# A change to a kernel

A Trainium2 kernel in Tile for eight cores. Each change is traced through the code before it is run; then its result is given, and at the end why.

## The inputs

From the reference program:

~~~python
kernel_name = 'mk_seq_postln_d1_jaxref_r8_450cb3'
_drawn_inputs = setup_float32
def setup_float32(seed: int=0):
    np.random.seed(seed)
    _w = jnp.asarray
    def _L0_attn_setup():
        import jax, jax.numpy as jnp
        import numpy as np
        import math
        EMBED_DIM = 128
        NUM_HEADS = 16
        HEAD_DIM = EMBED_DIM // NUM_HEADS
        key = jax.random.key(0)
        ks = jax.random.split(key, 5)
        B, S, D = (2, 256, EMBED_DIM)
        s = 1.0 / math.sqrt(D)
        x = jax.random.normal(ks[0], (B, S, D), dtype=jnp.float32)
        W_qkv = jax.random.normal(ks[1], (3 * D, D), dtype=jnp.float32) * s
        b_qkv = jax.random.normal(ks[2], (3 * D,), dtype=jnp.float32) * 0.01
        W_out = jax.random.normal(ks[3], (D, D), dtype=jnp.float32) * s
        b_out = jax.random.normal(ks[4], (D,), dtype=jnp.float32) * 0.01
        return {'x': x, 'W_qkv': W_qkv, 'b_qkv': b_qkv, 'W_out': W_out, 'b_out': b_out}
    _L0_attn_in = _L0_attn_setup()
    def _L0_ffn_setup():
        import jax, jax.numpy as jnp
        import numpy as np
        TOP_K = 8
        key = jax.random.key(0)
        ks = jax.random.split(key, 6)
        B, S, D, F, E = (2, 128, 128, 64, 64)
        x = jax.random.normal(ks[0], (B, S, D), dtype=jnp.float32)
        centroids = jax.random.normal(ks[1], (E, D), dtype=jnp.float32) * 0.05
        expert_biases = jnp.zeros((E,), dtype=jnp.float32)
        Ws_up = jax.random.normal(ks[2], (D, F), dtype=jnp.float32) / np.sqrt(D)
        Ws_down = jax.random.normal(ks[3], (F, D), dtype=jnp.float32) / np.sqrt(F)
        W_up = jax.random.normal(ks[4], (E, D, F), dtype=jnp.float32) / np.sqrt(D)
        W_down = jax.random.normal(ks[5], (E, F, D), dtype=jnp.float32) / np.sqrt(F)
        return {'x': x, 'centroids': centroids, 'expert_biases': expert_biases, 'Ws_up': Ws_up, 'Ws_down': Ws_down, 'W_up': W_up, 'W_down': W_down}
    _L0_ffn_in = _L0_ffn_setup()
    _d = {'L0_attn_x': _L0_attn_in['x'], 'L0_attn_W_qkv': _L0_attn_in['W_qkv'], 'L0_attn_b_qkv': _L0_attn_in['b_qkv'], 'L0_attn_W_out': _L0_attn_in['W_out'], 'L0_attn_b_out': _L0_attn_in['b_out'], 'L0_ffn_centroids': _L0_ffn_in['centroids'], 'L0_ffn_expert_biases': _L0_ffn_in['expert_biases'], 'L0_ffn_Ws_up': _L0_ffn_in['Ws_up'], 'L0_ffn_Ws_down': _L0_ffn_in['Ws_down'], 'L0_ffn_W_up': _L0_ffn_in['W_up'], 'L0_ffn_W_down': _L0_ffn_in['W_down']}
    _x0 = _d['L0_attn_x']
    _d['L0_attn_x'] = jax.random.normal(jax.random.fold_in(jax.random.key(0), 1), (4, 1024, 128), dtype=_x0.dtype)
    del _x0
    return _d
def setup_float32(seed=0):
    import zlib
    import numpy as np
    out = dict(_drawn_inputs(seed))
    spreads = {'L0_ffn_expert_biases': (0.0, 0.1)}
    factors = {}
    for name, (base, spread) in spreads.items():
        noise = np.random.default_rng([zlib.crc32(name.encode()), seed]).standard_normal(out[name].shape)
        drawn = base * np.exp(spread * noise) if base else spread * noise
        out[name] = jnp.asarray(drawn.astype(out[name].dtype))
    for name, factor in factors.items():
        out[name] = (out[name] * factor).astype(out[name].dtype)
    return out
def setup_inputs():
    return {k: jnp.asarray(v).astype(jnp.bfloat16) for k, v in setup_float32(0).items()}
~~~

## The kernel

This version passes the check below.

~~~python
from itertools import chain
import numpy as np
import ml_dtypes
import concourse.bass as bass
import concourse.tile as tile
from concourse import mybir
from concourse.masks import make_identity
BF = mybir.dt.bfloat16
F32 = mybir.dt.float32
ACTF = mybir.ActivationFunctionType
ALU = mybir.AluOpType
AX = mybir.AxisListType
ET = mybir.EngineType
S = 1024
H = 16
E = 64
NQ = 512
GROUPS = [(0, 256), (256, 128), (384, 128)]
NA = 384
DIST = [1e9] * H
KD = 12
KF = 25
DIAG_SHIFT = 48.0
RT8 = float(np.sqrt(8.0))
def input_shard_spec():
    return {"L0_attn_x": (("core_a", "core_b"), None, None)}
def _bf(a):
    return np.asarray(a, dtype=np.float32).astype(ml_dtypes.bfloat16)
def _tables():
    slopes = 2.0 ** (-0.5 * np.arange(H))
    ct = np.zeros((128, 3, 4), np.float32)
    tabs = np.zeros((128, S + NQ), np.float32)
    u = np.arange(S)
    halves = (((u // 128) * 128).astype(np.float32), (u % 128).astype(np.float32))
    k = np.arange(128)
    d = np.abs(k[:, None] - k[None, :])
    mask = np.zeros((128, H, 128), np.float32)
    for h in range(H):
        t, g = divmod(h, 4)
        b = 32 * g
        v = slopes[h] * np.sqrt(8.0)
        shift = float(_bf(v * DIAG_SHIFT))
        mask[:, h, :] = np.exp(shift / np.sqrt(8.0) - slopes[h] * d)
        pieces = []
        for _ in range(3):
            p = float(_bf(v))
            pieces.append(p)
            v -= p
        ct[b + 8:b + 11, 0, t] = 1.0
        ct[b + 11, 0, t] = shift
        ct[b + 24, 0, t] = shift
        for w, sg in ((1, 1.0), (2, -1.0)):
            ct[b + 11, w, t] = -1.0
            ct[b + 24, w, t] = 1.0
        for i, p in enumerate(pieces):
            for j in range(2):
                ct[b + 18 + 2 * i + j, 0, t] = p
                tabs[b + 12 + 2 * i + j, :S] = halves[j]
                tabs[b + 18 + 2 * i + j, S:] = -halves[j][:NQ]
                for w, sg in ((1, 1.0), (2, -1.0)):
                    ct[b + 12 + 2 * i + j, w, t] = sg * p
    pt = np.zeros((8, 128, 256), np.float32)
    for core in range(8):
        if core % 2 == 0:
            pt[core, :, :128] = np.eye(128)
        else:
            pt[core, :, 128:] = np.eye(128)[:, ::-1]
    return ct, _bf(tabs), _bf(mask), _bf(pt)
def _segments(q0, q1, hp):
    segs = []
    dist = max(DIST[hp], DIST[hp + 1])
    for kb in range(8):
        a = max(q0, int(max(-1e6, 128 * kb - dist)))
        b = min(q1, int(min(1e6, 128 * kb + 128 + dist)))
        if a >= b:
            continue
        cuts = sorted({a, b} | {x for x in (128 * kb, 128 * kb + 128) if a < x < b})
        for p, q in zip(cuts, cuts[1:]):
            kind = "m" if q <= 128 * kb else ("p" if p >= 128 * kb + 128 else "d")
            segs.append((kb, p, q, kind))
    return segs
def _units(segs, width=512):
    units, cur, used = [], [], 0
    for kb, a, b, kind in segs:
        while a < b:
            n = min(width - used, b - a)
            if n > 0:
                cur.append((kb, a, a + n, kind, used))
                used += n
                a += n
            if used == width:
                units.append((cur, used))
                cur, used = [], 0
    if cur:
        units.append((cur, used))
    return units
def kernel(tc, ins, outs):
    nc = tc.nc
    ct_np, tabs_np, mask_np, pt_np = _tables()
    ct_d = nc.inline_tensor(ct_np, name="ct_tab")
    tabs_d = nc.inline_tensor(tabs_np, name="tabs_tab")
    mask_d = nc.inline_tensor(mask_np.reshape(128, H * 128), name="mask_tab")
    pt_d = nc.inline_tensor(pt_np, name="pt_tab")
    x = ins["L0_attn_x"]
    out = outs[0]
    pid = nc.sync.partition_id()
    cw_d = nc.dram_tensor("cw_scratch", [2, 32, NA], BF)
    with (
        tc.sbuf_pool(name="const", bufs=1) as cst,
        tc.sbuf_pool(name="work", bufs=2) as wk,
        tc.psum_pool(name="psS", bufs=3) as psS,
        tc.psum_pool(name="psO", bufs=1) as psO,
        tc.psum_pool(name="psM", bufs=1) as psM,
    ):
        def st(shape, dt, name):
            return cst.tile(shape, dt, name=name)
        xs = st([128, 8, 128], BF, "xs")
        pt = st([128, 256], BF, "pt")
        wq = st([128, 3, 128], BF, "wq")
        idb = st([128, 128], BF, "idb")
        ctab = st([128, 3, 4], F32, "ctab")
        tabs = st([128, S + NQ], BF, "tabs")
        bcol = st([128, 2], BF, "bcol")
        idpad = st([128, 4, 128], BF, "idpad")
        mask = st([128, H, 128], BF, "mask")
        wo = st([128, 128], BF, "wo")
        bvc = st([128, 1], BF, "bvc")
        boutb = st([128, 128], BF, "boutb")
        cen = st([64, 128], BF, "cen")
        ebias = st([128, E], BF, "ebias")
        wsu = st([128, 64], BF, "wsu")
        wsd = st([64, 128], BF, "wsd")
        wu = st([128, E, 64], BF, "wu")
        wd = st([128, 32, 128], BF, "wd")
        bq = ins["L0_attn_b_qkv"]
        make_identity(nc, idb[:])
        nc.scalar.dma_start(out=wq[:], in_=ins["L0_attn_W_qkv"].rearrange("(a p) d -> p a d", p=128))
        nc.scalar.dma_start(out=xs[:, 0:4, :], in_=x[0, 0:512].rearrange("(b p) d -> p b d", p=128))
        nc.sync.dma_start(out=pt[:], in_=pt_d[bass.ds(pid, 1)].rearrange("o p f -> (o p) f"))
        nc.scalar.dma_start(out=xs[:, 4:8, :], in_=x[0, 512:1024].rearrange("(b p) d -> p b d", p=128))
        nc.sync.dma_start(out=bcol[:], in_=bq[0:256].rearrange("(a c) -> c a", a=2))
        nc.scalar.dma_start(out=ctab[:], in_=ct_d[:, :, :])
        nc.sync.dma_start(out=tabs[:], in_=tabs_d[:, :])
        nc.sync.dma_start(out=mask[:], in_=mask_d[:, :].rearrange("p (h q) -> p h q", h=H))
        nc.sync.dma_start(out=wo[:], in_=ins["L0_attn_W_out"][:, :])
        nc.sync.dma_start(out=bvc[:], in_=bq[256:384].rearrange("(d o) -> d o", o=1))
        nc.sync.dma_start(out=boutb[:], in_=ins["L0_attn_b_out"].rearrange("(o d) -> o d", o=1).partition_broadcast(128))
        nc.sync.dma_start(out=cen[:], in_=ins["L0_ffn_centroids"][:, :])
        nc.sync.dma_start(
            out=ebias[:], in_=ins["L0_ffn_expert_biases"].rearrange("(o e) -> o e", o=1).partition_broadcast(128)
        )
        nc.sync.dma_start(out=wsu[:], in_=ins["L0_ffn_Ws_up"][:, :])
        nc.sync.dma_start(out=wsd[:], in_=ins["L0_ffn_Ws_down"][:, :])
        nc.sync.dma_start(out=wu[:], in_=ins["L0_ffn_W_up"].rearrange("e d f -> d e f"))
        nc.sync.dma_start(out=wd[:], in_=ins["L0_ffn_W_down"].rearrange("(i two) f d -> (two f) i d", two=2))
        wpad = st([128, 2, 4, 128], BF, "wpad")
        nc.vector.memset(wpad[:], 0.0)
        nc.vector.memset(idpad[:], 0.0)
        nc.vector.tensor_copy(
            idpad[:].rearrange("p t (g m) -> p (t g) m", m=32)[:, :, 0:8], idb[:].rearrange("p (h m) -> p h m", m=8)
        )
        vaug = st([128, 8, H, 32], BF, "vaug")
        nc.gpsimd.memset(vaug[:, 0:4], 1.0)
        nc.gpsimd.memset(vaug[:, 4:8], 1.0)
        nhalf = st([128, 4], F32, "nhalf")
        nc.gpsimd.memset(nhalf[:], -0.5)
        warm = st([1, 8], F32, "warm")
        nc.vector.memset(warm[:], 0.0)
        idf = st([128, 128], F32, "idf")
        pf = st([128, 128], F32, "pf")
        cvec = st([128, 3, 4], F32, "cvec")
        xT = st([128, S], BF, "xT")
        qT = st([128, 2, 4, NQ], BF, "qT")
        kT = st([128, 4, S], BF, "kT")
        wvo = st([128, 2, 128], BF, "wvo")
        x1 = st([128, 4, 128], F32, "x1")
        x1T = st([128, NQ], F32, "x1T")
        x1b = st([128, NQ], BF, "x1b")
        cwT = st([64, NQ], BF, "cwT")
        res = st([128, 4, 128], BF, "res")
        sel = st([64, E, 64], BF, "sel")
        cenT = st([128, 64], F32, "cenT")
        biasb = st([128, 128], F32, "biasb")
        cwb = st([128, 32, NA], BF, "cwb")
        osb = [st([128, 4, n], F32, f"osb{g}") for g, (_, n) in enumerate(GROUPS)]
        def s_tile(name):
            return psS.tile([128, 2, 512], F32, name=name, tag="S")
        sus = []
        for g, (c0, n) in enumerate(GROUPS):
            for t in range(4):
                ua = _units(_segments(c0, c0 + n, 4 * t))
                ub = _units(_segments(c0, c0 + n, 4 * t + 2))
                m = max(len(ua), len(ub))
                for i in range(m):
                    sus.append((g, t, [u[i] if i < len(u) else None for u in (ua, ub)], i == 0, i == m - 1))
        first = {}
        lastu = {}
        for i, (g, t, us, _, _) in enumerate(sus):
            for hh in range(2):
                if us[hh] is not None:
                    lastu[(g, t, hh)] = i
        def scores(i):
            g, t, us, _, _ = sus[i]
            tiles = []
            work = [[], []]
            for hh in range(2):
                if us[hh] is None:
                    tiles.append(None)
                    continue
                sp = s_tile("sp")
                tiles.append(sp)
                for kb, a, b, kind, off in us[hh][0]:
                    for e in range(2):
                        work[hh].append((sp[:, e, off:off + b - a], 32 * (2 * hh + e), kb, a, b, kind))
            for j in range(0, max(len(w) for w in work), 2):
                for hh in range(2):
                    for o, r0, kb, a, b, kind in work[hh][j:j + 2]:
                        kk = KD if kind == "d" else KF
                        nc.tensor.matmul(
                            o, lhsT=kT[r0:r0 + kk, t, kb * 128:(kb + 1) * 128],
                            rhs=qT[r0:r0 + kk, 1 if kind == "m" else 0, t, a:b],
                            start=True, stop=True,
                        )
            return tiles
        def exps(i, tiles):
            g, t, us, _, _ = sus[i]
            ps = []
            for hh in range(2):
                if us[hh] is None:
                    ps.append(None)
                    continue
                unit, used = us[hh]
                p = wk.tile([128, 2, 512], BF, name="p", tag="p", bufs=6)
                nc.scalar.activation(p[:, :, 0:used], tiles[hh][:, :, 0:used], ACTF.Exp, scale=float(1.0 / RT8))
                ps.append(p)
            return ps
        def masks(i, ps):
            g, t, us, _, _ = sus[i]
            for hh in range(2):
                if us[hh] is None:
                    continue
                hp = 4 * t + 2 * hh
                p = ps[hh]
                for kb, a, b, kind, off in us[hh][0]:
                    if kind == "d":
                        m0 = a - 128 * kb
                        nc.vector.tensor_mul(
                            p[:, :, off:off + b - a], p[:, :, off:off + b - a], mask[:, hp:hp + 2, m0:m0 + b - a]
                        )
        oacc = {}
        def pvs(i, ps):
            g, t, us, fst, lst = sus[i]
            c0, n = GROUPS[g]
            if fst:
                oacc[0] = psO.tile([128, n], F32, name="o", tag="O")
            o = oacc[0]
            work = [[], []]
            for hh in range(2):
                if us[hh] is None:
                    continue
                merged = []
                for kb, a, b, kind, off in us[hh][0]:
                    if merged and merged[-1][0] == kb and merged[-1][2] == a:
                        merged[-1][2] = b
                    else:
                        merged.append([kb, a, b, off])
                for mi, (kb, a, b, off) in enumerate(merged):
                    last = lastu[(g, t, hh)] == i and mi == len(merged) - 1
                    for e in range(2):
                        work[hh].append((kb, a, b, off, 2 * hh + e, e, last))
            for j in range(0, max(len(w) for w in work), 2):
                for hh in range(2):
                    for kb, a, b, off, gi, e, last in work[hh][j:j + 2]:
                        key = (g, t, gi)
                        nc.tensor.matmul(
                            o[32 * gi:32 * gi + 32, a - c0:b - c0],
                            lhsT=vaug[:, kb, 4 * t + gi, :], rhs=ps[hh][:, e, off:off + b - a],
                            start=key not in first, stop=last, skip_group_check=True,
                            tile_position=(0, 32 * gi),
                        )
                        first[key] = True
            if lst:
                nc.vector.tensor_copy(osb[g][:, t, :], o[:])
        with tc.manual_schedule(engines={ET.PE, ET.Activation, ET.DVE}):
            nc.scalar.activation(warm[:], warm[:], ACTF.Exp)
            wT = psM.tile([128, 3, 128], BF, name="wT", tag="M")
            for a in range(3):
                nc.tensor.transpose(wT[:, a, :], wq[:, a, :], idb[:])
            for a in range(2):
                nc.vector.tensor_copy(
                    wpad[:, a].rearrange("p t (g m) -> p (t g) m", m=32)[:, :, 0:8],
                    wT[:, a, :].rearrange("p (h m) -> p h m", m=8),
                )
            nc.scalar.copy(wvo[:, 0, :], wT[:, 2, :])
            xps = []
            for half in range(2):
                xp = s_tile("xp")[:, 0, :]
                xps.append(xp)
                for j in range(4):
                    b = half * 4 + j
                    o = xp[:, j * 128:(j + 1) * 128]
                    nc.tensor.matmul(o, lhsT=xs[:, b, :], rhs=pt[:, 0:128], start=True, stop=False)
                    nc.tensor.matmul(o, lhsT=xs[:, 7 - b, :], rhs=pt[:, 128:256], start=False, stop=True)
                if half == 0:
                    nc.vector.tensor_copy(xT[:, 0:256], xps[0][:, 0:256])
                    nc.vector.tensor_copy(xT[:, 256:512], xps[0][:, 256:512])
                    bp = psO.tile([128, 4, 2], F32, name="bp", tag="O")
                    for t in range(4):
                        nc.tensor.matmul(bp[:, t, :], lhsT=idpad[:, t, :], rhs=bcol[:], start=True, stop=True)
                    for w, a in ((0, 1), (1, 0), (2, 0)):
                        nc.vector.tensor_add(cvec[:, w, :], ctab[:, w, :], bp[:, :, a])
                    k0 = s_tile("k0")
                    for c in (0, 256):
                        nc.tensor.matmul(k0[:, 0, c:c + 256], lhsT=wpad[:, 1, 0, :], rhs=xT[:, c:c + 256], start=True, stop=True)
                        nc.tensor.matmul(k0[:, 1, c:c + 256], lhsT=wpad[:, 0, 0, :], rhs=xT[:, c:c + 256], start=True, stop=True)
            nc.scalar.copy(xT[:, 512:1024], xps[1])
            def evac_k(t, ps, c0, a, b):
                nc.vector.scalar_tensor_tensor(
                    kT[:, t, c0 + a:c0 + b], ps[:, a:b], cvec[:, 0, t:t + 1], tabs[:, c0 + a:c0 + b], op0=ALU.add, op1=ALU.add
                )
            def proj_k(t, c0, ps):
                nc.tensor.matmul(ps, lhsT=wpad[:, 1, t, :], rhs=xT[:, c0:c0 + 512], start=True, stop=True)
                evac_k(t, ps, c0, 0, 512)
            def evac_q(t, ps, w, a, b):
                nc.vector.scalar_tensor_tensor(
                    qT[:, w, t, a:b], ps[:, a:b], cvec[:, 1 + w, t:t + 1], tabs[:, S + a:S + b],
                    op0=ALU.add, op1=ALU.add if w == 0 else ALU.subtract,
                )
            def proj_v(half, ps):
                for j in range(4):
                    kb = half * 4 + j
                    nc.tensor.matmul(
                        ps[:, j * 128:(j + 1) * 128], lhsT=xT[:, kb * 128:(kb + 1) * 128], rhs=wvo[:, 0, :], start=True, stop=True
                    )
                nc.vector.tensor_copy(
                    vaug[:, half * 4:half * 4 + 4, :, 0:8], ps.rearrange("p (b h m) -> p b h m", b=4, m=8)
                )
            q0 = k0[:, 1, :]
            evac_k(0, k0[:, 0, :], 0, 0, 256)
            for w in range(2):
                evac_q(0, q0, w, 0, 256)
            tiles = scores(0)
            evac_k(0, k0[:, 0, :], 0, 256, 512)
            m1 = psM.tile([128, 512], F32, name="m1", tag="M")
            proj_v(0, m1[:])
            for w in range(2):
                evac_q(0, q0, w, 256, 512)
            def fill_setup():
                ps = psM.tile([128, 512], F32, name="f", tag="M")
                proj_k(0, 512, ps[:])
                yield
                ps = psM.tile([128, 512], F32, name="f", tag="M")
                proj_v(1, ps[:])
                yield
                for t in range(1, 4):
                    ps = psM.tile([128, 512], F32, name="f", tag="M")
                    proj_k(t, 0, ps[:])
                    yield
                    ps = psM.tile([128, 512], F32, name="f", tag="M")
                    nc.tensor.matmul(ps[:], lhsT=wpad[:, 0, t, :], rhs=xT[:, 0:512], start=True, stop=True)
                    for w in range(2):
                        evac_q(t, ps[:], w, 0, 512)
                    yield
                    ps = psM.tile([128, 512], F32, name="f", tag="M")
                    proj_k(t, 512, ps[:])
                    yield
                nc.vector.tensor_copy(idf[:], idb[:])
                nc.vector.tensor_add(pf[:], pt[:, 0:128], pt[:, 128:256])
                nc.gpsimd.tensor_copy(sel[:], idb[0:64, 0:64].unsqueeze(2).broadcast_to([64, E, 64]))
                ps = psM.tile([128, 128], BF, name="f", tag="M")
                nc.tensor.transpose(ps[:], wo[:], idb[:])
                nc.vector.tensor_copy(wvo[:, 1, :], ps[:])
                bvr = wk.tile([128, 128], BF, name="bvr", tag="bvr")
                nc.vector.tensor_copy(bvr[:], bvc[:].broadcast_to([128, 128]))
                yield
                ps = psM.tile([128, 128], F32, name="f", tag="M")
                nc.tensor.matmul(ps[:], lhsT=bvr[:], rhs=wvo[:, 1, :], start=True, stop=True)
                nc.vector.tensor_add(biasb[:], ps[:], boutb[:])
                yield
                ps = psM.tile([128, 64], BF, name="f", tag="M")
                nc.tensor.transpose(ps[:], cen[:], idb[0:64, 0:64])
                nc.vector.tensor_copy(cenT[:], ps[:])
                yield
            def fill_post(g):
                c0, n = GROUPS[g]
                nt = n // 128
                j0 = c0 // 128
                ats = []
                for j in range(nt):
                    ot = psM.tile([128, 4, 128], F32, name="ot", tag="M")
                    for t in range(4):
                        nc.tensor.transpose(ot[:, t, :], osb[g][:, t, j * 128:(j + 1) * 128], idf[:])
                    ov = ot[:].rearrange("p t (g m) -> p (t g) m", m=32)
                    rden = wk.tile([128, H, 1], F32, name="rden", tag="rden")
                    nc.vector.reciprocal(rden[:], ov[:, :, 8:9])
                    at = wk.tile([128, H, 8], BF, name="at", tag="at")
                    nc.vector.tensor_mul(at[:], ov[:, :, 0:8], rden[:].broadcast_to([128, H, 8]))
                    ats.append(at)
                    yield
                aT = psM.tile([128, nt, 128], BF, name="aT", tag="M")
                for j in range(nt):
                    nc.tensor.transpose(aT[:, j, :], ats[j][:].rearrange("p h m -> p (h m)"), idb[:])
                attT = wk.tile([128, nt, 128], BF, name="attT", tag="attT")
                nc.vector.tensor_copy(attT[:], aT[:])
                yield
                z = psM.tile([128, nt, 128], F32, name="z", tag="M")
                for j in range(nt):
                    jj = j0 + j
                    nc.tensor.matmul(z[:, j, :], lhsT=pt[:, 0:128], rhs=xs[:, jj, :], start=True, stop=False)
                    nc.tensor.matmul(z[:, j, :], lhsT=pt[:, 128:256], rhs=xs[:, 7 - jj, :], start=False, stop=False)
                    nc.tensor.matmul(z[:, j, :], lhsT=attT[:, j, :], rhs=wvo[:, 1, :], start=False, stop=True)
                zsb = wk.tile([128, nt, 128], F32, name="zsb", tag="zsb")
                nc.vector.tensor_add(zsb[:], z[:], biasb[:].unsqueeze(1).broadcast_to([128, nt, 128]))
                yield
                stats = wk.tile([128, nt, 6], F32, name="stats", tag="stats")
                mv = wk.tile([128, nt, 2], F32, name="mv", tag="mv")
                for j in range(nt):
                    nc.vector.bn_stats(stats[:, j, :], zsb[:, j, :])
                    nc.vector.bn_aggr(mv[:, j, :], stats[:, j, :])
                rstd = rstd_of(mv, nt)
                for j in range(nt):
                    nc.vector.tensor_scalar(
                        x1[:, j0 + j, :], zsb[:, j, :], mv[:, j, 0:1], rstd[:, j:j + 1], op0=ALU.subtract, op1=ALU.mult
                    )
                yield
                xt = psM.tile([128, nt, 128], F32, name="xt", tag="M")
                for j in range(nt):
                    nc.tensor.transpose(xt[:, j, :], x1[:, j0 + j, :], pf[:])
                nc.vector.tensor_copy(x1T[:, c0:c0 + n], xt[:].rearrange("p j q -> p (j q)"))
                nc.vector.tensor_copy(x1b[:, c0:c0 + n], x1T[:, c0:c0 + n])
                yield
                af = psM.tile([128, nt, E], F32, name="af", tag="M")
                for j in range(nt):
                    nc.tensor.matmul(
                        af[:, j, :], lhsT=x1T[:, c0 + j * 128:c0 + (j + 1) * 128], rhs=cenT[:], start=True, stop=True
                    )
                bi = wk.tile([128, nt, E], F32, name="bi", tag="bi")
                nc.vector.tensor_add(bi[:], af[:], ebias[:].unsqueeze(1).broadcast_to([128, nt, E]))
                top = wk.tile([128, nt, 8], F32, name="top", tag="top")
                rep = wk.tile([128, nt, E], F32, name="rep", tag="rep")
                for j in range(nt):
                    nc.vector.max(top[:, j, :], bi[:, j, :])
                    nc.vector.match_replace(
                        out=rep[:, j, :], in_to_replace=top[:, j, :], in_values=bi[:, j, :], imm_value=-3.0e38
                    )
                msk = wk.tile([128, nt, E], F32, name="msk", tag="msk")
                nc.vector.tensor_tensor(msk[:], rep[:], bi[:], op=ALU.not_equal)
                yield
                sg = wk.tile([128, nt, E], F32, name="sg", tag="sg")
                nc.scalar.activation(sg[:], af[:], ACTF.Tanh, scale=0.5)
                w2 = wk.tile([128, nt, E], F32, name="w2", tag="w2")
                nc.vector.tensor_scalar(sg[:], sg[:], 0.5, 0.5, op0=ALU.mult, op1=ALU.add)
                nc.vector.tensor_mul(w2[:], sg[:], msk[:])
                sm = wk.tile([128, nt, 1], F32, name="sm", tag="sm")
                nc.vector.tensor_reduce(sm[:], w2[:], axis=AX.X, op=ALU.add)
                nc.vector.tensor_scalar(sm[:], sm[:], 1e-8, None, op0=ALU.add)
                nc.vector.reciprocal(sm[:], sm[:])
                cw = wk.tile([128, nt, E], BF, name="cw", tag="cw")
                nc.vector.tensor_mul(cw[:], w2[:], sm[:].broadcast_to([128, nt, E]))
                yield
                cT = psM.tile([64, nt, 128], BF, name="cT", tag="M")
                for j in range(nt):
                    nc.tensor.transpose(cT[:, j, :], cw[:, j, :], idb[:])
                nc.vector.tensor_copy(cwT[:, c0:c0 + n], cT[:].rearrange("p j q -> p (j q)"))
                if g < len(GROUPS) - 1:
                    nc.sync.dma_start(
                        out=cw_d[:, :, c0:c0 + n].rearrange("two i n -> i two n"), in_=cwT[:, c0:c0 + n]
                    )
                if g == len(GROUPS) - 2:
                    for c in range(4):
                        for e2 in range(2):
                            nc.sync.dma_start(
                                out=cwb[64 * e2:64 * e2 + 64, 8 * c:8 * c + 8].rearrange("p i n -> p (i n)"),
                                in_=cw_d[e2, 8 * c:8 * c + 8].rearrange("i n -> (i n)").unsqueeze(0).partition_broadcast(64),
                            )
                yield
            def rstd_of(mv, nt):
                vpe = wk.tile([128, nt], F32, name="vpe", tag="vpe")
                nc.vector.tensor_scalar(vpe[:], mv[:, :, 1], 1e-5, None, op0=ALU.add)
                rstd = wk.tile([128, nt], F32, name="rstd", tag="rstd")
                nc.gpsimd.tensor_tensor(rstd[:], vpe[:], nhalf[:, 0:nt], op=ALU.pow)
                return rstd
            fill = fill_setup()
            pend = None
            for i in range(len(sus)):
                if i and sus[i][0] != sus[i - 1][0]:
                    pvs(*pend)
                    fill = chain(fill, fill_post(sus[i - 1][0]))
                    pend = None
                ps = exps(i, tiles)
                next(fill, None)
                if pend is not None:
                    pvs(*pend)
                if i + 1 < len(sus):
                    tiles = scores(i + 1)
                masks(i, ps)
                if sus[i][0] > 0:
                    next(fill, None)
                pend = (i, ps)
            pvs(*pend)
            for _ in fill:
                pass
            fill = fill_post(len(GROUPS) - 1)
            def moe_b(fill):
                c0, n = NA, NQ - NA
                nt = n // 128
                j0 = c0 // 128
                pool, tag = psM, "M"
                npu = 1024 // n
                nu = 32 // npu
                hss = {}
                def up(u):
                    ut = s_tile("up")
                    uv = ut[:].rearrange("p a b -> p (a b)").rearrange("p (i n) -> p i n", n=n)
                    for i in range(npu):
                        pr = u * npu + i
                        nc.tensor.matmul(
                            uv[:, i, :], lhsT=wu[:, 2 * pr:2 * pr + 2, :].rearrange("p e f -> p (e f)"),
                            rhs=x1b[:, c0:c0 + n], start=True, stop=True,
                        )
                    hs = wk.tile([128, npu, n], BF, name="hs", tag="hs", bufs=3)
                    nc.scalar.activation(hs[:], uv, ACTF.Silu)
                    return hs
                sht = s_tile("sh")
                sh = sht[0:64, 0, 0:n]
                nc.tensor.matmul(sh, lhsT=wsu[:], rhs=x1b[:, c0:c0 + n], start=True, stop=True)
                shs = wk.tile([64, n], BF, name="shs", tag="shs")
                nc.scalar.activation(shs[:], sh, ACTF.Silu)
                hss[0] = up(0)
                dn = pool.tile([128, nt, 128], F32, name="dn", tag=tag)
                for j in range(nt):
                    nc.tensor.matmul(
                        dn[:, j, :], lhsT=pf[:], rhs=x1[:, j0 + j, :], start=(j == 0), stop=False, skip_group_check=True
                    )
                for j in range(nt):
                    nc.tensor.matmul(
                        dn[:, j, :], lhsT=shs[:, j * 128:(j + 1) * 128], rhs=wsd[:], start=False, stop=False,
                        skip_group_check=True,
                    )
                gss = {}
                def down(u):
                    for i in range(npu):
                        pr = u * npu + i
                        for j in range(nt):
                            nc.tensor.matmul(
                                dn[:, j, :], lhsT=gss[u][:, i, j * 128:(j + 1) * 128], rhs=wd[:, pr, :],
                                start=False, stop=(pr == 31), skip_group_check=True,
                            )
                for u in range(nu):
                    if u + 1 < nu:
                        hss[u + 1] = up(u + 1)
                    gs = wk.tile([128, npu, n], BF, name="gs", tag="gs", bufs=3)
                    bt = s_tile("bc")
                    bv = bt[:].rearrange("p a b -> p (a b)").rearrange("p (i n) -> p i n", n=n)
                    for i in range(npu):
                        pr = u * npu + i
                        nc.tensor.matmul(
                            bv[:, i, :], lhsT=sel[:, 2 * pr:2 * pr + 2, :].rearrange("p e f -> p (e f)"),
                            rhs=cwT[:, c0:c0 + n], start=True, stop=True,
                        )
                    nc.vector.tensor_mul(gs[:], hss[u][:], bv)
                    gss[u] = gs
                    next(fill, None)
                    if u >= 1:
                        down(u - 1)
                down(nu - 1)
                for _ in fill:
                    pass
                norm_out(dn, j0, nt)
            def moe_a(fill):
                nt = NA // 128
                def up(u):
                    ut = s_tile("up")
                    for i in range(2):
                        pr = 2 * u + i
                        nc.tensor.matmul(
                            ut[:, i, 0:NA], lhsT=wu[:, 2 * pr:2 * pr + 2, :].rearrange("p e f -> p (e f)"),
                            rhs=x1b[:, 0:NA], start=True, stop=True,
                        )
                    hs = wk.tile([128, 2, NA], BF, name="hsa", tag="hsa", bufs=4)
                    nc.scalar.activation(hs[:], ut[:, :, 0:NA], ACTF.Silu)
                    return hs
                dn = psO.tile([128, NA], F32, name="dna", tag="O")
                def down(u, gs):
                    for i in range(2):
                        pr = 2 * u + i
                        nc.tensor.matmul(dn[:], lhsT=wd[:, pr, :], rhs=gs[:, i, :], start=False, stop=(pr == 31))
                sh = s_tile("sh")[0:64, 0, 0:NA]
                nc.tensor.matmul(sh, lhsT=wsu[:], rhs=x1b[:, 0:NA], start=True, stop=True)
                shs = wk.tile([64, NA], BF, name="shsa", tag="shsa", bufs=1)
                nc.scalar.activation(shs[:], sh, ACTF.Silu)
                hs = up(0)
                nc.tensor.matmul(dn[:], lhsT=wsd[:], rhs=shs[:], start=True, stop=False)
                prev = None
                for u in range(16):
                    nxt = up(u + 1) if u < 15 else None
                    next(fill, None)
                    gs = wk.tile([128, 2, NA], BF, name="gsa", tag="gsa", bufs=3)
                    nc.vector.tensor_mul(gs[:], hs[:], cwb[:, 2 * u:2 * u + 2, :])
                    if prev is not None:
                        down(*prev)
                    prev = (u, gs)
                    hs = nxt
                down(*prev)
                for _ in fill:
                    pass
                ds = wk.tile([128, NA], F32, name="dsa", tag="dsa", bufs=1)
                nc.vector.tensor_add(ds[:], dn[:], x1T[:, 0:NA])
                yield
                dt = psO.tile([128, nt, 128], F32, name="dta", tag="O")
                for j in range(nt):
                    nc.tensor.transpose(dt[:, j, :], ds[:, j * 128:(j + 1) * 128], idf[:])
                yield
                norm_out(dt, 0, nt)
                yield
            def norm_out(dn, j0, nt):
                stats = wk.tile([128, nt, 6], F32, name="stats2", tag="stats2")
                mv = wk.tile([128, nt, 2], F32, name="mv2", tag="mv2")
                for j in range(nt):
                    nc.vector.bn_stats(stats[:, j, :], dn[:, j, :])
                    nc.vector.bn_aggr(mv[:, j, :], stats[:, j, :])
                rstd = rstd_of(mv, nt)
                for j in range(nt):
                    nc.vector.tensor_scalar(
                        res[:, j0 + j, :], dn[:, j, :], mv[:, j, 0:1], rstd[:, j:j + 1], op0=ALU.subtract, op1=ALU.mult
                    )
            every_a = st([128, 8, NA], BF, "every_a")
            every_b = st([128, 8, NQ - NA], BF, "every_b")
            o4 = out.rearrange("(b) (hf j p) d -> p b hf j d", hf=2, p=128)
            pieces = [(every_a, 0, NA), (every_b, NA, NQ - NA)]
            def send(cc, k):
                ev, c0, n = pieces[k]
                cc.remote_dma_broadcast_einops(
                    ev[:], res[:].rearrange("p j d -> p (j d)")[:, c0:c0 + n],
                    remote_sem=cc.sems[k], repeat="R p f -> S p R f",
                )
            def store(cc, k):
                ev, c0, n = pieces[k]
                cc.wait_inc(cc.sems[k], 16, acquire=[ev[:]])
                for j in range(n // 128):
                    jj = c0 // 128 + j
                    for hf in range(2):
                        dj = jj if hf == 0 else 3 - jj
                        src = ev[:, :, j * 128:(j + 1) * 128].rearrange("p (b hf) d -> p b hf d", hf=2)
                        (nc.sync if hf == 0 else nc.scalar).dma_start(out=o4[:, :, hf, dj, :], in_=src[:, :, hf, :])
            with tc.collective(replica_groups=[list(range(8))], shared_outs=[every_a[:], every_b[:]], sems=2) as cc:
                tail = moe_a(fill)
                next(tail)
                moe_b(tail)
                send(cc, 0)
                send(cc, 1)
                store(cc, 0)
                store(cc, 1)
~~~

## The check

Each version is built for the chip and then run in the instruction-level simulator with its race detector on. The run must end, and the outputs must be finite and agree with the reference within bounds. A version can fail by a data race, a semaphore race, a deadlock, NaN or inf, wrong values, a read of memory that it has not written, or a refusal by the build. The simulator fills memory that was never written with NaN and refuses most reads of bytes that still belong to an earlier tile. Tile gives a tile its slot at its first write; tiles of one tag take their slots in the order in which the code first writes them, while other ready work may be reordered; a deadlock over slots is found when the kernel is built.

## Change 1, to the kernel above

~~~diff
--- before.py
+++ after.py
@@ -15,7 +15,7 @@
 H = 16
 E = 64
 NQ = 512
-GROUPS = [(0, 256), (256, 128), (384, 128)]
+GROUPS = [(0, 384), (384, 128)]
 NA = 384
 DIST = [1e9] * H
 KD = 12
@@ -182,6 +182,7 @@
         cenT = st([128, 64], F32, "cenT")
         biasb = st([128, 128], F32, "biasb")
         cwb = st([128, 32, NA], BF, "cwb")
+        at = [st([128, n // 128, H, 8], BF, f"at{g}") for g, (_, n) in enumerate(GROUPS)]
         osb = [st([128, 4, n], F32, f"osb{g}") for g, (_, n) in enumerate(GROUPS)]
         def s_tile(name):
             return psS.tile([128, 2, 512], F32, name=name, tag="S")
@@ -281,7 +282,7 @@
                         first[key] = True
             if lst:
                 nc.vector.tensor_copy(osb[g][:, t, :], o[:])
-        with tc.manual_schedule(engines={ET.PE, ET.Activation, ET.DVE}):
+        with tc.manual_schedule(engines={ET.PE, ET.Activation}):
             nc.scalar.activation(warm[:], warm[:], ACTF.Exp)
             wT = psM.tile([128, 3, 128], BF, name="wT", tag="M")
             for a in range(3):
@@ -348,6 +349,7 @@
             def fill_setup():
                 ps = psM.tile([128, 512], F32, name="f", tag="M")
                 proj_k(0, 512, ps[:])
+                nc.vector.tensor_copy(idf[:], idb[:])
                 yield
                 ps = psM.tile([128, 512], F32, name="f", tag="M")
                 proj_v(1, ps[:])
@@ -364,7 +366,6 @@
                     ps = psM.tile([128, 512], F32, name="f", tag="M")
                     proj_k(t, 512, ps[:])
                     yield
-                nc.vector.tensor_copy(idf[:], idb[:])
                 nc.vector.tensor_add(pf[:], pt[:, 0:128], pt[:, 128:256])
                 nc.gpsimd.tensor_copy(sel[:], idb[0:64, 0:64].unsqueeze(2).broadcast_to([64, E, 64]))
                 ps = psM.tile([128, 128], BF, name="f", tag="M")
@@ -381,25 +382,26 @@
                 nc.tensor.transpose(ps[:], cen[:], idb[0:64, 0:64])
                 nc.vector.tensor_copy(cenT[:], ps[:])
                 yield
+            def norm_t(g, t):
+                nt = GROUPS[g][1] // 128
+                ot = psM.tile([128, nt, 128], F32, name="ot", tag="M")
+                for j in range(nt):
+                    nc.tensor.transpose(ot[:, j, :], osb[g][:, t, j * 128:(j + 1) * 128], idf[:])
+                ov = ot[:].rearrange("p j (g m) -> p j g m", m=32)
+                rden = wk.tile([128, nt, 4, 1], F32, name="rden", tag="rden")
+                nc.vector.reciprocal(rden[:], ov[:, :, :, 8:9])
+                nc.vector.tensor_mul(
+                    at[g][:, :, 4 * t:4 * t + 4, :], ov[:, :, :, 0:8], rden[:].broadcast_to([128, nt, 4, 8])
+                )
             def fill_post(g):
                 c0, n = GROUPS[g]
                 nt = n // 128
                 j0 = c0 // 128
-                ats = []
-                for j in range(nt):
-                    ot = psM.tile([128, 4, 128], F32, name="ot", tag="M")
-                    for t in range(4):
-                        nc.tensor.transpose(ot[:, t, :], osb[g][:, t, j * 128:(j + 1) * 128], idf[:])
-                    ov = ot[:].rearrange("p t (g m) -> p (t g) m", m=32)
-                    rden = wk.tile([128, H, 1], F32, name="rden", tag="rden")
-                    nc.vector.reciprocal(rden[:], ov[:, :, 8:9])
-                    at = wk.tile([128, H, 8], BF, name="at", tag="at")
-                    nc.vector.tensor_mul(at[:], ov[:, :, 0:8], rden[:].broadcast_to([128, H, 8]))
-                    ats.append(at)
-                    yield
+                norm_t(g, 3)
+                yield
                 aT = psM.tile([128, nt, 128], BF, name="aT", tag="M")
                 for j in range(nt):
-                    nc.tensor.transpose(aT[:, j, :], ats[j][:].rearrange("p h m -> p (h m)"), idb[:])
+                    nc.tensor.transpose(aT[:, j, :], at[g][:, j].rearrange("p h m -> p (h m)"), idb[:])
                 attT = wk.tile([128, nt, 128], BF, name="attT", tag="attT")
                 nc.vector.tensor_copy(attT[:], aT[:])
                 yield
@@ -482,6 +484,7 @@
                 return rstd
             fill = fill_setup()
             pend = None
+            ready, ready_next = [], []
             for i in range(len(sus)):
                 if i and sus[i][0] != sus[i - 1][0]:
                     pvs(*pend)
@@ -491,11 +494,15 @@
                 next(fill, None)
                 if pend is not None:
                     pvs(*pend)
+                    ready, ready_next = ready_next, []
                 if i + 1 < len(sus):
                     tiles = scores(i + 1)
                 masks(i, ps)
-                if sus[i][0] > 0:
-                    next(fill, None)
+                for gt in ready:
+                    norm_t(*gt)
+                ready = []
+                if sus[i][4] and sus[i][1] < 3:
+                    ready_next.append(sus[i][:2])
                 pend = (i, ps)
             pvs(*pend)
             for _ in fill:
~~~

### Trace

1. The hunks, in order.
   - `GROUPS` becomes `[(0, 384), (384, 128)]`. Segments, units, `oacc` width, `osb` shapes and every `nt` follow it.
   - `at` becomes two const tiles, [128, 3, 16, 8] and [128, 1, 16, 8] BF.
   - `ET.DVE` leaves `manual_schedule`.
   - The write of `idf` moves to the first piece of `fill_setup`.
   - `norm_t(g, t)` replaces the per-j loop of `fill_post`, using tag "M" and tag "rden". `aT` reads `at[g]`.
   - The loop gains `ready` and `ready_next`, and loses the second `next(fill, None)` in later groups.

2. Units of the new group 0, by hand. `_segments(0, 384, 0)` has infinite distance.
   - kb 0 gives (0, 0, 128, "d") and (0, 128, 384, "p").
   - kb 1 gives "m" 0–128, "d" 128–256 and "p" 256–384.
   - kb 2 gives "m" 0–256 and "d" 256–384; kb 3 to 7 give "m" 0–384 each.
   - The total is 8 × 384 = 3072 columns, or 6 units of 512.
   - Unit 0 holds kb 0 d 0–128 at offset 0, kb 0 p 128–384 at offset 128, and kb 1 m 0–128 at offset 384.
   - The last unit holds kb 6 256–384 and kb 7 0–384.
   
   Group 1 has 8 × 128 = 1024 columns, 2 units per t. `sus` therefore has 4 × 6 + 4 × 2 = 32 entries.

3. Does everything that `scores(0)` reads exist when it is issued? The prologue is:
   `evac_k(0, k0[:, 0, :], 0, 0, 256)`
   `for w in range(2): evac_q(0, q0, w, 0, 256)`
   `tiles = scores(0)`
   and only afterwards
   `evac_q(0, q0, w, 256, 512)`.
   
   Keys: kb 0 and kb 1 are columns 0–255 of `kT[:, 0]`, which the first `evac_k` wrote. Queries: `rhs=qT[r0:r0 + kk, 1 if kind == "m" else 0, t, a:b]` with the "p" segment is `qT[r0:r0+25, 0, 0, 128:384]`. Columns 128–255 are written; columns 256–383 are not.

4. Could another line write those columns first? `qT` is a const tile with one buffer and no memset. Its only writer is `evac_q`. The `fill_setup` calls write t = 1 to 3. For t = 0 only the two calls quoted above exist, and the second follows `scores(0)` in the code. In the old grouping unit 0 was kb 0 and kb 1 with q 0–256, which matched the first half exactly; the new unit 0 reaches 384.

5. Could the freed DVE order rescue the read by moving the second `evac_q` earlier? Tile takes its dependencies from the traced order. The matmul is traced before the write, so the overlap in `qT` becomes a write-after-read edge: the write waits for the matmul. DVE freedom cannot lift that edge. All four heads (gi 0 to 3) issue this p segment, so the read happens on every schedule. The simulator's unwritten SBUF is NaN.

6. Later units of t = 0: `scores(1)` is issued in iteration 0 after `next(fill)`, hence after the second `evac_q` and the second `evac_k`; it reads q 0–384 and kb 1, 2. Units 3 to 5 need keys 512 and up, from `proj_k(0, 512, ...)` in fill piece 1. These are covered. For t = 1, `scores(6)` is traced in iteration 5 after six pieces; `proj_k(1, 0)`, q and `proj_k(1, 512)` are pieces 3 to 5. For t = 2, `scores(12)` follows 12 pieces and needs pieces 6 to 8. Only unit 0 is early.

7. `norm_t` timing: the last unit of (0, 0) is i = 5, so (0, 0) enters `ready_next` there. In iteration 6 `pvs` of i = 5 writes `osb[0][:, 0]`, then `ready` takes the entry and `norm_t(0, 0)` reads it. For (0, 2) the last unit is i = 17 and the norm comes at 18. t = 3 is left to `fill_post`, whose chain starts after `pvs(*pend)` at the group change. `idf` is written in piece 1, in iteration 0. All of `at[g]` is filled before `aT`.

8. Does an `ot` cut into a tag-"M" tile that a later piece still reads? `af` is the one held across a yield, read by the Tanh of the next piece. `fill_post(0)` has 8 pieces for i = 24 to 31: `af` at 29, its Tanh at 30. Group 1's `norm_t` falls at 26, 28 and 30, and at 30 it comes after `next(fill)`. So `af` is finished with before the next `ot`, and no slot cycle arises there. The eighth piece, with `cwT` and the `cwb` loads, runs at i = 31, before `moe_a`.

9. Shapes and space. `o` is [128, 384] F32, 1536 bytes, within a 2 KiB bank; `ot`, `z` and `xt` at nt = 3 are also 1536. PSUM stays at 6 + 1 + 1 banks. `at` adds 1024 bytes of const and drops 512 of work; other work tiles grow by a few hundred bytes a buffer, a small growth. In `norm_t`, `reciprocal` and `tensor_mul` each take one PSUM tensor and write SBUF, which the Trainium skill's PSUM page allows for VectorE (at most one PSUM tensor input). `len(GROUPS) - 2` is 0, so group 0 writes `cw_d` columns 0–383 and then loads `cwb`; NA = 384 matches.

10. Weighing. The regrouping makes the first scores unit read `qT[:, 0, 0, 256:384]` before any line writes it, on every schedule and at the very start of attention. The `norm_t` pipeline, slots and sizes hold. The forecast is a failure by a read of memory never written.

Verdict before the run: it reads memory that it has not written, or goes out of bounds (chance of passing: 4 in 100).

### Result

The version read memory that it had not written, or went out of bounds.

~~~text
concourse.bass_interp.WorkerFailure: Worker process crashed during simulation: 1 (exit code 1), 2 (exit code 1), 3 (exit code 1), 5 (exit code 1), 7 (exit code 1), 8 (exit code 1)
Worker 1 raised RuntimeError: Attempt to read data for sbuf tensor qT_165 (id: 32) accessed memory that's partially uninitialized
(The other workers' errors are in this exception's `raised`, and on stderr.)
~~~

## Trying a fix

Step 3 found it: the partially uninitialized tensor `qT_165`, reported by worker 1, is `qT`, read by `scores(0)` over queries 128 to 383 with only 0 to 255 written. The first `evac_q` pair must reach 384; the second keeps the remainder.

~~~diff
--- before.py
+++ after.py
@@ -340,5 +340,5 @@
             evac_k(0, k0[:, 0, :], 0, 0, 256)
             for w in range(2):
-                evac_q(0, q0, w, 0, 256)
+                evac_q(0, q0, w, 0, 384)
             tiles = scores(0)
             evac_k(0, k0[:, 0, :], 0, 256, 512)
@@ -346,5 +346,5 @@
             proj_v(0, m1[:])
             for w in range(2):
-                evac_q(0, q0, w, 256, 512)
+                evac_q(0, q0, w, 384, 512)
             def fill_setup():
                 ps = psM.tile([128, 512], F32, name="f", tag="M")
~~~

Unit 0 now reads only queries 0 to 383 and keys 0 to 255, all written before it. `k0` already holds all 512 columns, so the wider read is covered, and no tile or slot is added. Group 1 starts at query 384, long after the second pair. A fault hidden behind the NaN read, in the freed DVE order or `norm_t`, remains possible, but steps 6 to 9 hold on recount. Chance of passing: 90 in 100.

The patched version passed the check.

The pass confirms that widening the first pair supplies all that unit 0 reads. It is a cure: no fault is hidden and the change is kept, though the patched version was not run on a chip. The first `scores(0)` now waits for wider evacuations, and the `w` = 1 one is wider than unit 0 needs, since its "m" segment reads queries 0 to 127. The two edited lines were tested together, not one by one.

## Why change 1 failed

A read gets only what was written before it in the traced order; a write traced later is held behind the read and cannot supply it. This comes from the check's statement on unwritten memory and from Tile's tracking of overlapping accesses. Before the change, the first group `(0, 256)` ended exactly where the first evacuations did. A chip would be harmed (not run): the scores would use stale SBUF contents.

The trace in hindsight. The forecast was right, and steps 3 to 5 decided it. Recounted: 3072 columns in 6 units, 1024 in 2, 32 entries in `sus`, and 8 pieces of `fill_post(0)` for i = 24 to 31 all agree. Step 1 is too wide in one phrase: not every `nt` follows `GROUPS`, since `moe_a` and `moe_b` take theirs from `NA` and `NQ`, which did not change; nothing later rests on it. The failing run stops at its first bad read, so it says nothing about step 7. The patched version, which differs only in the two `evac_q` splits, shows that the `norm_t` order, slots and space pass the check. Step 5 rests on Tile keeping the traced order for dependencies, and the failing run agrees with it.

To carry over. When a change widens the first group of a tiled loop whose operands are written in pieces, recompute the column range the first unit reads and compare it with the pieces written before that unit is issued.
